# A change to a kernel

A Trainium2 kernel in raw Bass. Each change is traced through the code before it is run; then its result is given, and at the end why.

## The inputs

From the reference program:

~~~python
kernel_name = 'mk_adaln_ffn_d1_seqx_r4_ea4fd5'
_drawn_inputs = setup_inputs
def setup_inputs(seed: int=0):
    np.random.seed(seed)
    _w = jnp.asarray
    def _rec_inputs():
        import jax
        import jax.numpy as jnp
        _rk = jax.random.key(seed)
        x = -0.000125 + 0.9999 * jax.random.normal(jax.random.fold_in(_rk, 1), (32, 64, 1024), jnp.float32)
        _lenS = 64 - jax.random.randint(jax.random.fold_in(_rk, 7), (32,), 0, max(1, 64 // 4) + 1, jnp.int32)
        _lenS2 = 64 - jax.random.randint(jax.random.fold_in(_rk, 8), (32,), 0, max(1, 64 // 4) + 1, jnp.int32)
        itok_B_0_7 = jax.random.randint(jax.random.fold_in(_rk, 11), (32,), 0, 8, jnp.int32)
        return (x, itok_B_0_7)
    x, itok_B_0_7 = _rec_inputs()
    def _L0_cond_setup():
        import jax, jax.numpy as jnp
        import numpy as np
        TOP_K = 2
        LANG_BIAS = 5.0
        SCALING = 32.0 / 16.0
        LANGUAGE_PAD_ID = -1
        key = jax.random.key(seed)
        ks = jax.random.split(key, 6)
        B, T, D, O, E, R = (4, 512, 1024, 1024, 8, 16)
        x = jax.random.normal(ks[0], (B, T, D), dtype=jnp.float32)
        language_ids = jax.random.randint(ks[1], (B,), 0, E).astype(jnp.int64)
        W = jax.random.normal(ks[2], (O, D), dtype=jnp.float32) * (1.0 / np.sqrt(D))
        Wr = jax.random.normal(ks[3], (E, D), dtype=jnp.float32) * (1.0 / np.sqrt(D))
        A = jax.random.normal(ks[4], (E, R, D), dtype=jnp.float32) * (1.0 / np.sqrt(D))
        Bm = jax.random.normal(ks[5], (O, R), dtype=jnp.float32) * 0.0
        Bm = jnp.broadcast_to(Bm, (E, O, R)) + jax.random.normal(ks[5], (E, O, R), dtype=jnp.float32) * 0.02
        return {'x': x, 'language_ids': language_ids, 'W': W, 'Wr': Wr, 'A': A, 'B': Bm}
    _L0_cond_all = _L0_cond_setup()
    _L0_cond_in = {k: v for k, v in _L0_cond_all.items() if k in ('W', 'Wr', 'A', 'B')}
    del _L0_cond_all
    def _L0_ffn_setup():
        import jax, jax.numpy as jnp
        import numpy as np
        OUT, IN, RANK = (1024, 1024, 256)
        B, T = (4, 1024)
        key = jax.random.key(seed)
        kx, ku, ks, kv = jax.random.split(key, 4)
        x = jax.random.normal(kx, (B, T, IN), dtype=jnp.float32)
        U = jax.random.normal(ku, (OUT, RANK), dtype=jnp.float32) / np.sqrt(OUT)
        S = jax.random.uniform(ks, (RANK,), dtype=jnp.float32, minval=0.1, maxval=10.0)
        S = jnp.sort(S)[::-1]
        V = jax.random.normal(kv, (IN, RANK), dtype=jnp.float32) / np.sqrt(IN)
        return {'x': x, 'U': U, 'S': S, 'V': V}
    _L0_ffn_all = _L0_ffn_setup()
    _L0_ffn_in = {k: v for k, v in _L0_ffn_all.items() if k in ('U', 'S', 'V')}
    del _L0_ffn_all
    return {'x': x, 'itok_B_0_7': itok_B_0_7, 'L0_cond_W': _L0_cond_in['W'], 'L0_cond_Wr': _L0_cond_in['Wr'], 'L0_cond_A': _L0_cond_in['A'], 'L0_cond_B': _L0_cond_in['B'], 'L0_ffn_U': _L0_ffn_in['U'], 'L0_ffn_S': _L0_ffn_in['S'], 'L0_ffn_V': _L0_ffn_in['V']}
def setup_inputs(seed=0):
    import zlib
    import numpy as np
    out = dict(_drawn_inputs(seed))
    spreads = {}
    factors = {'L0_cond_Wr': 4.052}
    for name, (base, spread) in spreads.items():
        noise = np.random.default_rng([zlib.crc32(name.encode()), seed]).standard_normal(out[name].shape)
        drawn = base * np.exp(spread * noise) if base else spread * noise
        out[name] = jnp.asarray(drawn.astype(out[name].dtype))
    for name, factor in factors.items():
        out[name] = (out[name] * factor).astype(out[name].dtype)
    return out
~~~

## The kernel

This version passes the check below. Parts that the changes do not touch are left out, as marked.

~~~python
from contextlib import ExitStack
import concourse.bass as bass
from concourse import mybir
F32 = mybir.dt.float32
F32R = mybir.dt.float32r
I32 = mybir.dt.int32
U32 = mybir.dt.uint32
ALU = mybir.AluOpType
ACT = mybir.ActivationFunctionType
LANG_BIAS = 5.0
SCALING = 32.0 / 16.0
def adaln_ffn(nc, xt, x, ids, VW, W, AW, B, U, S, out):
    P = 128
    TILES, _, DC, _ = xt.shape
    D = DC * P
    E = 8
    ER = AW.shape[2] - E
    R = ER // E
    OC, _, HQ = W.shape
    O = OC * P
    RANK = U.shape[1] * P
    MC = RANK // P
    BANK = 512
    HALF = D // BANK
    CPB = BANK // P
    LOG = ER
    Z0 = ER + E
    COLS = ER + E + RANK
    TCOLS = ER + E + P
    MH = HQ // P
    WRING = 4
    XTR = 4
    XR = 6
    GATE_STEPS = 7
    FINS = 4
# ... lines 36 to 38 left out
    with ExitStack() as ctx:
        def sb(name, shape, dt):
            return ctx.enter_context(nc.sbuf_tensor(name, shape, dt))
        def bank(name):
            return ctx.enter_context(nc.psum_tensor(name, [P, BANK], F32))
        def sem(name):
            return ctx.enter_context(nc.semaphore(name))
        x_all = sb("x_all", [P, XR, D], F32)
        xt_raw = sb("xt_raw", [P, XTR, DC, P], F32)
        xT_hi = sb("xT_hi", [P, XTR, DC, P], F32R)
        xT_lo = sb("xT_lo", [P, XTR, DC, P], F32R)
# ... lines 50 to 63 left out
        bv_hi = sb("bv_hi", [P, RANK], F32R)
        bv_lo = sb("bv_lo", [P, RANK], F32R)
        ident = sb("ident", [P, P], F32)
# ... lines 67 to 81 left out
        gh = sb("gh", [P, 2, ER], F32)
        ghT_hi = sb("ghT_hi", [P, 2 * P], F32R)
        ghT_lo = sb("ghT_lo", [P, 2 * P], F32R)
        z_sb = sb("z_sb", [P, 2, P], F32)
        zs = sb("zs", [P, 5, P], F32)
        zh = w_hi[:, :, :].rearrange("p c n -> p (c n)")[:, 0:2 * 7 * P].rearrange("p (q j n) -> p q j n", q=2, j=7)
        zl = w_lo[:, :, :].rearrange("p c n -> p (c n)")[:, 0:2 * 7 * P].rearrange("p (q j n) -> p q j n", q=2, j=7)
        w_flat = w_raw[:, :, :].rearrange("p c n -> p (c n)")
        b_raw = w_flat[:, 0:OC * ER].rearrange("p (c n) -> p c n", c=OC)
        u_raw = w_flat[:, OC * ER:OC * ER + MC * O].rearrange("p (m o) -> p m o", m=MC)
        y = vw_raw[:, :, :].rearrange("p c n -> p (c n)")[:, 0:MC * O].rearrange("p (m o) -> p m o", m=MC)
        tsum = vw_raw[:, :, :].rearrange("p c n -> p (c n)")[:, MC * O:2 * MC * O].rearrange("p (j n) -> p j n", n=BANK)
        ups = vw_raw[:, :, :].rearrange("p c n -> p (c n)")[:, 2 * MC * O:2 * MC * O + 3 * BANK].rearrange(
# ... lines 95 to 97 left out
        pj = [bank("pj0"), bank("pj1")]
        fin = [bank(f"fin{n}") for n in range(FINS)]
        gt = bank("gt")
        zt = bank("zt")
        gt_both = gt[:, 0:2 * P]
        bv_ps = gt[:, RANK:2 * RANK]
        zt_v = zt[:, :].rearrange("p (m t n) -> p m t n", m=MC, t=2)
        vw_load = [sem(f"vw_load{k}") for k in range(OC)]
        vw_rest_load = sem("vw_rest_load")
        w_load = [sem(f"w_load{k}") for k in range(OC)]
# ... lines 108 to 135 left out
        bv_lo_done = sem("bv_lo_done")
        xt_hi = sem("xt_hi")
        xt_lo = sem("xt_lo")
# ... lines 139 to 142 left out
        exp_done = sem("exp_done")
        gh_done = sem("gh_done")
        gt_done = sem("gt_done")
        gt_hi = sem("gt_hi")
        gt_lo = sem("gt_lo")
        z_copied = sem("z_copied")
        zt_done = sem("zt_done")
        x22_copied = sem("x22_copied")
        sums_done = sem("sums_done")
        za_hi = sem("za_hi")
        za_lo = sem("za_lo")
        zb_hi = sem("zb_hi")
        zb_lo = sem("zb_lo")
# ... lines 156 to 165 left out
        LAST = TILES - 1
        PAIRS = TILES // 2
        LAG = 4
        PRODS = 7
        READS = 6
        ADDS = 3
        bank_a, bank_b, bank_c, bank_d = fin
        def w_chunk(i):
            return vw_raw[:, i // 2, RANK:RANK + HQ] if i % 2 == 0 else w_raw[:, i // 2, :]
        block = ctx.enter_context(nc.Block())
        @block.sync
        def _(sp):
            def load_w(k):
                sp.dma_start(w_raw[:, k, :], W[k, :, :]).then_inc(w_load[k], 16)
            def load_xt(t):
                if t >= XTR:
                    sp.wait_ge(xt_lo, t - XTR + 1)
                sp.dma_start(xt_raw[:, t % XTR, :, :], xt[t, :, :, :]).then_inc(xt_load[t % XTR], 16)
            def load_x(t):
                if t >= XR:
                    sp.wait_ge(stored[t % XR], 16 * (t // XR))
                sp.dma_start(x_all[:, t % XR, :], x_v[t, :, :]).then_inc(x_load[t % XR], 16)
            def store_pair(p):
                sp.wait_ge(fin_read, READS * p + 6)
                sp.dma_start(out_v[2 * p, :, :], x_all[:, (2 * p) % XR, :]).then_inc(stored[(2 * p) % XR], 16)
                sp.wait_ge(side_add, ADDS * p + 3)
                sp.dma_start(out_v[2 * p + 1, :, :], x_all[:, (2 * p + 1) % XR, :]).then_inc(stored[(2 * p + 1) % XR], 16)
# ... lines 193 to 208 left out
            for t in range(1, XTR):
                load_xt(t)
            sp.dma_start(s_col[:, :], S).then_inc(s_load, 16)
            sp.wait_ge(w_lo_done, 12)
            sp.dma_start(u_raw, U).then_inc(u_load, 16)
            load_xt(XTR)
            for t in range(LAG):
                load_x(t)
            load_xt(XTR + 1)
            for t in range(LAG, XR):
                load_x(t)
            for p in range(1, PAIRS):
                if 2 * p + XTR < TILES:
                    load_xt(2 * p + XTR)
                    load_xt(2 * p + 1 + XTR)
                if 2 * p >= XR:
                    load_x(2 * p)
                    load_x(2 * p + 1)
                if p >= 2:
                    store_pair(p - 2)
            p = PAIRS - 2
            sp.wait_ge(fin_read, READS * p + 4)
            sp.dma_start(out_v[2 * p, :, 0:BANK], x_all[:, (2 * p) % XR, 0:BANK]).then_inc(stored[(2 * p) % XR], 16)
            sp.wait_ge(fin_read, READS * p + 5)
            sp.wait_ge(side_add, ADDS * p + 3)
            sp.dma_start(out_v[2 * p + 1, :, :], x_all[:, (2 * p + 1) % XR, :]).then_inc(stored[(2 * p + 1) % XR], 16)
            sp.wait_ge(fin_read, READS * p + 6)
            sp.dma_start(out_v[2 * p, :, BANK:D], x_all[:, (2 * p) % XR, BANK:D]).then_inc(stored[(2 * p) % XR], 16)
            for n in range(5):
                t, lo, hi = ((LAST - 1, 0, BANK), (LAST - 1, BANK, D), (LAST, 0, BANK),
# ... lines 239 to 245 left out
        def _(pool):
            nc.gpsimd.memset(zeros[:, :].bitcast(F32), 0.0).then_inc(const, 1)
            nc.gpsimd.memset(ident[:, :], 0.0).then_inc(const, 1)
            pool.wait_ge(const, 2)
            nc.gpsimd.affine_select(out=ident[:, :], in_=ident[:, :], compare_op=ALU.not_equal, fill=1.0,
                                    base=0, pattern=[[-1, P]], channel_multiplier=1).then_inc(const, 1)
            for e in range(E):
                nc.gpsimd.memset(iota_e[:, e:e + 1], float(e)).then_inc(const, 1)
            def split_x(t):
                pool.wait_ge(xt_hi, t + 1)
                nc.gpsimd.tensor_sub(xT_lo[:, t % XTR, :, :], xt_raw[:, t % XTR, :, :],
                                     xT_hi[:, t % XTR, :, :].bitcast(F32)).then_inc(xt_lo, 1)
            def make_tsum(j):
                if j == 1:
                    pool.wait_ge(tsum_done, 1)
                if j == 3:
                    pool.wait_ge(tsum_done, 2)
                a, b = ((y[:, 0, BANK:], y[:, 0, 0:BANK]), (y[:, 1, BANK:], tsum[:, 0, :]),
                        (y[:, 1, BANK:], y[:, 0, BANK:]), (y[:, 1, 0:BANK], tsum[:, 1, :]))[j]
                nc.gpsimd.tensor_sub(tsum[:, j, :], a, b).then_inc(tsum_done, 1)
            def side(t, n, j):
                cols = slice(n * BANK, (n + 1) * BANK)
                pool.wait_ge(x_load[t % XR], 16 * (t // XR + 1))
                nc.gpsimd.tensor_add(x_all[:, t % XR, cols], x_all[:, t % XR, cols], ups[:, j, :]).then_inc(side_add, 1)
            def sides(p):
                pool.wait_ge(fin_read, READS * p + 1)
                side(2 * p + 1, 0, 1)
                side(2 * p, 1, 1)
                pool.wait_ge(fin_read, READS * p + 3)
                side(2 * p + 1, 1, 2)
            split_x(0)
            pool.wait_ge(w_lo_done, 2 * OC)
            split_x(1)
            split_x(2)
            split_x(3)
            pool.wait_ge(y_done, MC)
            make_tsum(0)
            make_tsum(1)
            pool.wait_ge(gh_done, 2)
            make_tsum(2)
            make_tsum(3)
# ... lines 287 to 300 left out
        def _(pe):
            def triple(dst, l_hi, l_lo, r_hi, r_lo, first, last, shared=False):
                nc.tensor.matmul(dst, l_hi, r_hi, start=first, stop=False, skip_group_check=shared)
                nc.tensor.matmul(dst, l_hi, r_lo, start=False, stop=False, skip_group_check=shared)
                return nc.tensor.matmul(dst, l_lo, r_hi, start=False, stop=last, skip_group_check=shared)
            def p_dst(h, m):
                j = MH * h + m
                return fin[j // 2][:, RANK * (j % 2):RANK * (j % 2 + 1)]
# ... lines 309 to 330 left out
            def p_chunk(i):
# ... lines 332 to 335 left out
                for m in range(MH):
# ... lines 337 to 339 left out
                    if k == OC - 1 and m % 2 == 1:
                        last.then_inc(p_ready, 1)
                if k < OC - 1:
                    last.then_inc(w_used, 1)
            def project(t):
                q, r = t % 2, t % XTR
                pe.wait_ge(xt_lo, t + 1)
                if t >= 2:
                    pe.wait_ge(gh_done, t - 1)
                    pe.wait_ge(z_copied, t - 1)
                for k in range(DC):
                    if t == 0 and k == 0:
                        pe.wait_ge(aw_lo, 1)
                    if t == 0 and k % 2 == 0:
                        pe.wait_ge(p_lo, k // 2 + 1)
                    last = triple(pj[q][:, 0:TCOLS], xT_hi[:, r, k, :], xT_lo[:, r, k, :],
                                  proj_hi[:, k, 0:TCOLS], proj_lo[:, k, 0:TCOLS], k == 0, k == DC - 1)
                    if t >= 2 and t % 2 == 0 and k == MH:
                        mix(t // 2 - 1)
                last.then_inc(pj_done, 1)
            def half_t(p):
                r = (2 * p) % XTR
                dst = zt_v[:, 1, :, :]
                for k in range(DC):
                    last = triple(dst, proj_hi[:, k, TCOLS:COLS], proj_lo[:, k, TCOLS:COLS],
                                  xT_hi[:, r:r + 2, k, :], xT_lo[:, r:r + 2, k, :], k == 0, False, shared=True)
                    if k == MH + 1:
                        pe.wait_ge(z_copied, 2 * p + 2)
                        for t in range(2):
                            nc.tensor.matmul(zt_v[:, 0, t, :], z_sb[:, t, :], ident[:, :], start=False, stop=False,
                                             is_transpose=True, skip_group_check=True)
                last.then_inc(xt_used, 1)
            def zt_free(p):
                pe.wait_ge(za_lo, p)
                pe.wait_ge(sums_done, 4 * p)
            def transpose_gh(p):
                pe.wait_ge(gh_done, 2 * p + 2)
                if p >= 1:
                    pe.wait_ge(gt_lo, p)
                for t in range(2):
                    last = nc.tensor.transpose(gt[:, t * P:(t + 1) * P], gh[:, t, :], ident[:, :])
                last.then_inc(gt_done, 1)
            def mix(p):
                if p == 0:
                    pe.wait_ge(bv_lo_done, 1)
                pe.wait_ge(gt_lo, p + 1)
                for m in range(MC):
                    cols = slice(m * P, (m + 1) * P)
                    last = triple(zt[:, 2 * m * P:2 * (m + 1) * P], bv_hi[:, cols], bv_lo[:, cols],
                                  ghT_hi[:, :], ghT_lo[:, :], False, True, shared=True)
                last.then_inc(zt_done, 1)
            def product(p, dst, x, y_hi, y_lo, first, last):
                q = p % 2
                triple(dst[:, :], zh[:, q, x, :], zl[:, q, x, :], y_hi, y_lo, first, last, shared=True).then_inc(prod, 1)
            def us(m, n):
                cols = slice(n * BANK, (n + 1) * BANK)
                return us_hi[:, m, cols], us_lo[:, m, cols]
            def t_of(j):
                return th[:, j, :], tl[:, j, :]
            def free_bank(p, read_count):
                if p >= 1:
                    pe.wait_ge(fin_read, READS * (p - 1) + read_count)
            def p1(p):
                pe.wait_ge(za_lo, p + 1)
                if p == 0:
                    pe.wait_ge(us_lo_done, 1)
                free_bank(p, 4)
                product(p, bank_a, 0, *us(0, 0), True, False)
            def p6(p):
                pe.wait_ge(zb_lo, p + 1)
                if p == 0:
                    pe.wait_ge(tl_done, 1)
                free_bank(p, 1)
                product(p, bank_b, 4, *t_of(1), True, True)
            def p7(p):
# ... lines 415 to 418 left out
            def p5(p):
                free_bank(p, 6)
                product(p, bank_d, 3, *t_of(0), True, False)
            def p2(p):
                if p == 0:
                    pe.wait_ge(us_lo_done, MC)
                pe.wait_ge(u_copied, p + 1)
                product(p, bank_a, 1, *us(1, 0), False, True)
            def p4(p):
                pe.wait_ge(fin_read, READS * p + 2)
                product(p, bank_c, 2, *t_of(3), False, True)
            def p3(p):
                pe.wait_ge(fin_read, READS * p + 3)
                product(p, bank_d, 6, *us(1, 1), False, True)
# ... lines 433 to 438 left out
            def second_part(p):
                p4(p)
                p3(p)
            def expand(q, dst, x, lo, hi):
                for m in range(MC):
                    last = triple(dst[:, 0:hi - lo], zh[:, q, x + m, :], zl[:, q, x + m, :],
                                  us_hi[:, m, lo:hi], us_lo[:, m, lo:hi], m == 0, m == MC - 1)
                last.then_inc(end_prod, 1)
# ... lines 447 to 466 left out
            for p in range(1, PAIRS):
# ... lines 468 to 472 left out
                    second_part(p - 2)
                zt_free(p)
                half_t(p)
                transpose_gh(p)
            p = PAIRS - 2
            q = (PAIRS - 1) % 2
            p1(p)
# ... lines 480 to 482 left out
            p5(p)
            p2(p)
            second_part(p)
            pe.wait_ge(za_lo, PAIRS)
            expand(q, bank_b, 0, 0, BANK)
            pe.wait_ge(fin_read, READS * p + 4)
            expand(q, bank_a, 0, BANK, D)
            pe.wait_ge(zb_lo, PAIRS)
            pe.wait_ge(fin_read, READS * p + 5)
            expand(q, bank_c, MC, 0, BANK)
# ... lines 493 to 497 left out
        def _(act):
# ... lines 499 to 516 left out
            def split_x(t):
                act.wait_ge(xt_load[t % XTR], 16 * (t // XTR + 1))
                if t >= XTR:
                    act.wait_ge(xt_used, (t - XTR) // 2 + 1)
                nc.scalar.copy(xT_hi[:, t % XTR, :, :], xt_raw[:, t % XTR, :, :]).then_inc(xt_hi, 1)
            def split_us(m):
                nc.scalar.copy(us_hi[:, m, :], y[:, m, :]).then_inc(us_hi_done, 1)
            def make_y(m):
                nc.scalar.activation(y[:, m, :], u_raw[:, m, :], ACT.Copy, scale=s_col[:, m:m + 1]).then_inc(y_done, 1)
            def split_t(b):
                act.wait_ge(tsum_done, 2 * b + 2)
                nc.scalar.copy(th[:, 2 * b:2 * b + 2, :], tsum[:, 2 * b:2 * b + 2, :]).then_inc(th_done, 1)
            def zh_free(p):
                if p >= 2:
                    act.wait_ge(prod, PRODS * (p - 1))
            def split_za(p):
                act.wait_ge(zt_done, p + 1)
                zh_free(p)
                nc.scalar.copy(zh[:, p % 2, 0:MC, :], zt_v[:, :, 0, :]).then_inc(za_hi, 1)
            def split_zb_plain(p):
                act.wait_ge(za_lo, p + 1)
                nc.scalar.copy(zh[:, p % 2, MC:2 * MC, :], zt_v[:, :, 1, :]).then_inc(zb_hi, 1)
            def copy_x22(p):
                if p >= 1:
                    act.wait_ge(zb_lo, p)
                nc.scalar.copy(zs[:, 0, :], zt_v[:, 1, 1, :]).then_inc(x22_copied, 1)
            def split_zb(p):
                act.wait_ge(sums_done, 4 * p + 4)
                nc.scalar.copy(zh[:, p % 2, 2:7, :], zs[:, :, :]).then_inc(zb_hi, 1)
            def copy_u(p):
                act.wait_ge(prod, PRODS * p + 1)
                if p >= 1:
                    act.wait_ge(fin_read, READS * (p - 1) + 1)
                nc.scalar.copy(ups[:, 0, :], bank_a[:, :]).then_inc(u_copied, 1)
            def split_gh(p):
                act.wait_ge(gt_done, p + 1)
                nc.scalar.copy(ghT_hi[:, :], gt_both).then_inc(gt_hi, 1)
            def copy_z(t):
                act.wait_ge(gate_step, GATE_STEPS * t + 1)
                nc.scalar.copy(z_sb[:, t % 2, :], pj[t % 2][:, Z0:TCOLS]).then_inc(z_copied, 1)
            def exp_top(s):
                act.wait_ge(dtop_ready, s + 1)
                nc.scalar.activation(etop[:, :], dtop[:, :], ACT.Exp, accum_out=esum[:, :]).then_inc(exp_done, 1)
            def pair(p):
                if p < PAIRS - 1:
                    split_x(2 * p + 2)
                split_za(p - 1)
                copy_x22(p - 1)
                copy_u(p - 2)
                copy_z(2 * p)
                exp_top(2 * p)
                split_zb(p - 1)
                if p < PAIRS - 1:
                    split_x(2 * p + 3)
                copy_z(2 * p + 1)
                exp_top(2 * p + 1)
                split_gh(p)
            first = RANK + P
            act.dma_start(vw_raw[:, 0, first:], VW[0, :, first:]).then_inc(vw_rest_load, 16)
            act.dma_start(vw_raw[:, 1, :], VW[1, :, :]).then_inc(vw_load[1], 16)
            act.wait_ge(const, 3 + E)
            nc.scalar.activation(esum[:, :], iota_e[:, 0:1], ACT.Exp).then_inc(act_warm, 1)
            act.wait_ge(act_warm, 1)
            for i in range(2 * OC):
                if i % 2 == 0:
# ... lines 582 to 605 left out
            act.wait_ge(bv_done, 1)
            nc.scalar.activation(bv_hi[:, :], bv_ps, ACT.Copy, scale=SCALING).then_inc(bv_hi_done, 1)
            split_t(0)
            copy_z(1)
            exp_top(1)
            act.wait_ge(y_done, 2)
            split_us(1)
            split_gh(0)
            split_x(4)
            split_za(0)
            copy_x22(0)
            split_t(1)
            copy_z(2)
            exp_top(2)
            split_zb(0)
            copy_z(3)
            exp_top(3)
            split_x(5)
            split_gh(1)
            for p in range(2, PAIRS):
                pair(p)
            copy_u(PAIRS - 2)
# ... lines 628 to 630 left out
        def _(dve):
# ... lines 632 to 645 left out
            def split_us(m):
                dve.wait_ge(us_hi_done, m + 1)
                nc.vector.tensor_sub(us_lo[:, m, :], y[:, m, :], us_hi[:, m, :].bitcast(F32)).then_inc(us_lo_done, 1)
# ... lines 649 to 658 left out
            def gates_top(s):
                q = s % 2
                n = GATE_STEPS * s
                dve.wait_ge(pj_done, s + 1)
                nc.vector.scalar_tensor_tensor(logit[:, :], target[:, s, :], LANG_BIAS, pj[q][:, LOG:LOG + E],
                                               ALU.mult, ALU.add).then_inc(gate_step, 1)
                nc.vector.drain()
                nc.vector.max(top[:, :], logit[:, :]).then_inc(gate_step, 1)
                nc.vector.drain()
                nc.vector.tensor_scalar(dtop[:, :], top[:, 0:2], top[:, 0:1], None, ALU.subtract).then_inc(dtop_ready, 1)
                nc.vector.max_index(top_i[:, :], top[:, :], logit[:, :]).then_inc(gate_step, 1)
                dve.wait_ge(gate_step, n + 3)
                nc.vector.tensor_tensor(chosen[:, :, :],
                                        iota_e[:, :].rearrange("p (o e) -> p o e", o=1).to_broadcast([P, 2, E]),
                                        top_i[:, 0:2].rearrange("p (j o) -> p j o", o=1).to_broadcast([P, 2, E]),
                                        ALU.is_equal).then_inc(gate_step, 1)
            def gates_apply(s):
                q = s % 2
                n = GATE_STEPS * s
                dve.wait_ge(exp_done, s + 1)
                nc.vector.reciprocal(rsum[:, :], esum[:, :]).then_inc(gate_step, 1)
                dve.wait_ge(gate_step, n + 4)
                nc.vector.tensor_tensor(pick[:, :, :], chosen[:, :, :],
                                        etop[:, :].rearrange("p (j o) -> p j o", o=1).to_broadcast([P, 2, E]),
                                        ALU.mult).then_inc(gate_step, 1)
                dve.wait_ge(gate_step, n + 6)
                nc.vector.tensor_add(gate[:, :], pick[:, 0, :], pick[:, 1, :]).then_inc(gate_step, 1)
                dve.wait_ge(gate_step, n + 7)
                nc.vector.scalar_tensor_tensor(gh[:, q, :].rearrange("p (e r) -> p e r", e=E),
                                               pj[q][:, 0:ER].rearrange("p (e r) -> p e r", e=E), rsum[:, :],
                                               gate[:, :].rearrange("p (e o) -> p e o", o=1).to_broadcast([P, E, R]),
                                               ALU.mult, ALU.mult).then_inc(gh_done, 1)
            def split_gh(p):
                dve.wait_ge(gt_hi, p + 1)
                nc.vector.tensor_sub(ghT_lo[:, :], gt_both, ghT_hi[:, :].bitcast(F32)).then_inc(gt_lo, 1)
            def split_t(b):
                dve.wait_ge(th_done, b + 1)
                nc.vector.tensor_sub(tl[:, 2 * b:2 * b + 2, :], tsum[:, 2 * b:2 * b + 2, :],
                                     th[:, 2 * b:2 * b + 2, :].bitcast(F32)).then_inc(tl_done, 1)
            def split_za(p):
                dve.wait_ge(za_hi, p + 1)
                if p < PAIRS - 1:
                    dve.wait_ge(x22_copied, p + 1)
                nc.vector.tensor_sub(zl[:, p % 2, 0:MC, :], zt_v[:, :, 0, :],
                                     zh[:, p % 2, 0:MC, :].bitcast(F32)).then_inc(za_lo, 1)
            def split_zb_plain(p):
                dve.wait_ge(zb_hi, p + 1)
                nc.vector.tensor_sub(zl[:, p % 2, MC:2 * MC, :], zt_v[:, :, 1, :],
                                     zh[:, p % 2, MC:2 * MC, :].bitcast(F32)).then_inc(zb_lo, 1)
            def sums(p):
                n = 4 * p
                nc.vector.tensor_add(zs[:, 1, :], zt_v[:, 0, 1, :], zs[:, 0, :]).then_inc(sums_done, 1)
                dve.wait_ge(sums_done, n + 1)
                nc.vector.tensor_sub(zs[:, 2, :], zs[:, 1, :], zt_v[:, 0, 0, :]).then_inc(sums_done, 1)
                dve.wait_ge(sums_done, n + 2)
                nc.vector.tensor_sub(zs[:, 3, :], zs[:, 0, :], zs[:, 2, :]).then_inc(sums_done, 1)
                nc.vector.tensor_sub(zs[:, 4, :], zt_v[:, 1, 0, :], zs[:, 2, :]).then_inc(sums_done, 1)
            def split_zb(p):
                dve.wait_ge(zb_hi, p + 1)
                nc.vector.tensor_sub(zl[:, p % 2, 2:7, :], zs[:, :, :],
                                     zh[:, p % 2, 2:7, :].bitcast(F32)).then_inc(zb_lo, 1)
            def up(p, j):
                if j == 1:
                    dve.wait_ge(u_copied, p + 1)
                dve.wait_ge(prod, PRODS * p + j + 1)
                if p >= 1:
                    dve.wait_ge(side_add, ADDS * (p - 1) + 1 + j)
                if j == 2:
                    dve.wait_ge(fin_read, READS * p + 1)
                nc.vector.tensor_add(ups[:, j, :], (bank_b if j == 1 else bank_c)[:, :], ups[:, j - 1, :]).then_inc(fin_read, 1)
            def residual(p, src, after, t, n):
                cols = slice(n * BANK, (n + 1) * BANK)
# ... lines 731 to 733 left out
            def xb1(p):
                residual(p, bank_d, 4, 2 * p + 1, 1)
            def xa0(p):
                residual(p, bank_a, 5, 2 * p, 0)
            def xb0(p):
                dve.wait_ge(side_add, ADDS * p + 1)
                residual(p, bank_c, 6, 2 * p + 1, 0)
            def xa1(p):
                dve.wait_ge(side_add, ADDS * p + 2)
                residual(p, bank_d, 7, 2 * p, 1)
            def residual_end(n, src, t, lo, hi):
                dve.wait_ge(x_load[t % XR], 16 * (t // XR + 1))
                dve.wait_ge(end_prod, n + 1)
                nc.vector.tensor_add(x_all[:, t % XR, lo:hi], src[:, 0:hi - lo], x_all[:, t % XR, lo:hi]).then_inc(end_read, 1)
            def pair_2():
                split_zb(0)
                split_us(1)
                split_za(1)
                up(0, 1)
                up(0, 2)
                sums(1)
                gates_top(4)
                gates_apply(4)
                xb1(0)
                xa0(0)
                gates_top(5)
                gates_apply(5)
                xb0(0)
                xa1(0)
                split_gh(2)
            def pair(p):
                split_zb(p - 2)
                split_za(p - 1)
                sums(p - 1)
                gates_top(2 * p)
                gates_apply(2 * p)
                up(p - 2, 1)
                up(p - 2, 2)
                xb1(p - 2)
                xa0(p - 2)
                gates_top(2 * p + 1)
                gates_apply(2 * p + 1)
                xb0(p - 2)
                xa1(p - 2)
                if p == PAIRS - 1:
                    split_zb(p - 1)
                split_gh(p)
            dve.wait_ge(vw_load[0], 16)
            nc.vector.tensor_copy(w_hi[:, 0, 0:P], w_chunk(0)[:, 0:P]).then_inc(w_first_hi, 1)
            for i in range(2 * OC):
# ... lines 784 to 801 left out
            nc.vector.scalar_tensor_tensor(bv_lo[:, :], bv_ps, SCALING, bv_hi[:, :].bitcast(F32),
                                           ALU.mult, ALU.subtract).then_inc(bv_lo_done, 1)
            split_us(0)
            gates_top(1)
            gates_apply(1)
            split_gh(0)
            split_t(0)
            split_za(0)
            sums(0)
            gates_top(2)
            gates_apply(2)
            gates_top(3)
            gates_apply(3)
            split_t(1)
            split_gh(1)
            pair_2()
            for p in range(3, PAIRS):
                pair(p)
# ... lines 820 to 833 left out
def kernel(**inputs):
# ... lines 835 to 837 left out
    P = 128
    x = np.ascontiguousarray(inputs["x"])
    NB, SEQ, D = x.shape
    TILES, DC = NB * SEQ // P, D // P
    A, Wr, B, U, S, V = (np.asarray(inputs[n]) for n in
                         ("L0_cond_A", "L0_cond_Wr", "L0_cond_B", "L0_ffn_U", "L0_ffn_S", "L0_ffn_V"))
    E, R, _ = A.shape
    O, RANK = V.shape
    OC = O // P
    W = np.asarray(inputs["L0_cond_W"]).reshape(P, OC, D)
# ... lines 848 to 861 left out
    for name, a in laid.items():
        a = np.ascontiguousarray(a)
        arrays["in_" + name] = a
        args.append(nc.dram_tensor("in_" + name, a.shape, mybir.dt.from_np(a.dtype), kind="ExternalInput").ap())
    out = nc.dram_tensor("out", x.shape, F32, kind="ExternalOutput")
# ... lines 867 to 870 left out
~~~

## The check

Each version is built for the chip and then run in the instruction-level simulator with its race detector on. The run must end, and the outputs must be finite and agree with the reference within bounds. A version can fail by a data race, a semaphore race, a deadlock, NaN or inf, wrong values, a read of memory that it has not written, or a refusal by the build. The simulator fills memory that was never written with NaN and refuses most reads of bytes that still belong to an earlier tile.

## Change 1, to the kernel above

~~~diff
--- before.py
+++ after.py
@@ -83,11 +83,13 @@
         ghT_hi = sb("ghT_hi", [P, 2 * P], F32R)
         ghT_lo = sb("ghT_lo", [P, 2 * P], F32R)
         z_sb = sb("z_sb", [P, 2, P], F32)
-        zs = sb("zs", [P, 5, P], F32)
         zh = w_hi[:, :, :].rearrange("p c n -> p (c n)")[:, 0:2 * 7 * P].rearrange("p (q j n) -> p q j n", q=2, j=7)
         zl = w_lo[:, :, :].rearrange("p c n -> p (c n)")[:, 0:2 * 7 * P].rearrange("p (q j n) -> p q j n", q=2, j=7)
         w_flat = w_raw[:, :, :].rearrange("p c n -> p (c n)")
         b_raw = w_flat[:, 0:OC * ER].rearrange("p (c n) -> p c n", c=OC)
+        zs = w_flat[:, 0:8 * P].rearrange("p (j n) -> p j n", n=P)
+        blk = w_flat[:, 8 * P:16 * P].rearrange("p (q m n) -> p q m n", q=2, m=4)
+        tr = w_flat[:, 16 * P:24 * P].rearrange("p (q m n) -> p q m n", q=2, m=4)
         u_raw = w_flat[:, OC * ER:OC * ER + MC * O].rearrange("p (m o) -> p m o", m=MC)
         y = vw_raw[:, :, :].rearrange("p c n -> p (c n)")[:, 0:MC * O].rearrange("p (m o) -> p m o", m=MC)
         tsum = vw_raw[:, :, :].rearrange("p c n -> p (c n)")[:, MC * O:2 * MC * O].rearrange("p (j n) -> p j n", n=BANK)
@@ -99,9 +101,9 @@
         fin = [bank(f"fin{n}") for n in range(FINS)]
         gt = bank("gt")
         zt = bank("zt")
-        gt_both = gt[:, 0:2 * P]
         bv_ps = gt[:, RANK:2 * RANK]
-        zt_v = zt[:, :].rearrange("p (m t n) -> p m t n", m=MC, t=2)
+        zt_bank = [zt, gt]
+        zt_v = [b[:, :].rearrange("p (m t n) -> p m t n", m=MC, t=2) for b in zt_bank]
         vw_load = [sem(f"vw_load{k}") for k in range(OC)]
         vw_rest_load = sem("vw_rest_load")
         w_load = [sem(f"w_load{k}") for k in range(OC)]
@@ -143,11 +145,16 @@
         exp_done = sem("exp_done")
         gh_done = sem("gh_done")
         gt_done = sem("gt_done")
+        blk_done = sem("blk_done")
+        tr_load = sem("tr_load")
+        tr_diag = sem("tr_diag")
         gt_hi = sem("gt_hi")
         gt_lo = sem("gt_lo")
         z_copied = sem("z_copied")
         zt_done = sem("zt_done")
-        x22_copied = sem("x22_copied")
+        z_half_copied = sem("z_half_copied")
+        zb_copied = sem("zb_copied")
+        z0_done = sem("z0_done")
         sums_done = sem("sums_done")
         za_hi = sem("za_hi")
         za_lo = sem("za_lo")
@@ -166,6 +173,9 @@
         LAST = TILES - 1
         PAIRS = TILES // 2
         LAG = 4
+        SQ = 32
+        SQS = P // SQ
+        MOVES = 16 * SQS * (SQS - 1)
         PRODS = 7
         READS = 6
         ADDS = 3
@@ -217,6 +227,13 @@
             load_xt(XTR + 1)
             for t in range(LAG, XR):
                 load_x(t)
+            def move_blocks(p):
+                sp.wait_ge(blk_done, 3 * p)
+                for i in range(SQS):
+                    for j in range(SQS):
+                        if i != j:
+                            sp.dma_start(tr[SQ * j:SQ * (j + 1), p % 2, :, SQ * i:SQ * (i + 1)],
+                                         blk[SQ * i:SQ * (i + 1), p % 2, :, SQ * j:SQ * (j + 1)]).then_inc(tr_load, 16)
             for p in range(1, PAIRS):
                 if 2 * p + XTR < TILES:
                     load_xt(2 * p + XTR)
@@ -224,6 +241,8 @@
                 if 2 * p >= XR:
                     load_x(2 * p)
                     load_x(2 * p + 1)
+                if p < PAIRS - 1:
+                    move_blocks(p)
                 if p >= 2:
                     store_pair(p - 2)
             p = PAIRS - 2
@@ -255,6 +274,13 @@
                 pool.wait_ge(xt_hi, t + 1)
                 nc.gpsimd.tensor_sub(xT_lo[:, t % XTR, :, :], xt_raw[:, t % XTR, :, :],
                                      xT_hi[:, t % XTR, :, :].bitcast(F32)).then_inc(xt_lo, 1)
+            def split_x_half(t, h):
+                pool.wait_ge(xt_hi, t + 1)
+                ks = slice(h * MH, (h + 1) * MH)
+                op = nc.gpsimd.tensor_sub(xT_lo[:, t % XTR, ks, :], xt_raw[:, t % XTR, ks, :],
+                                          xT_hi[:, t % XTR, ks, :].bitcast(F32))
+                if h == 1:
+                    op.then_inc(xt_lo, 1)
             def make_tsum(j):
                 if j == 1:
                     pool.wait_ge(tsum_done, 1)
@@ -273,7 +299,8 @@
                 side(2 * p, 1, 1)
                 pool.wait_ge(fin_read, READS * p + 3)
                 side(2 * p + 1, 1, 2)
-            split_x(0)
+            split_x_half(0, 0)
+            split_x_half(0, 1)
             pool.wait_ge(w_lo_done, 2 * OC)
             split_x(1)
             split_x(2)
@@ -346,6 +373,7 @@
                 pe.wait_ge(xt_lo, t + 1)
                 if t >= 2:
                     pe.wait_ge(gh_done, t - 1)
+                if 2 <= t < 4:
                     pe.wait_ge(z_copied, t - 1)
                 for k in range(DC):
                     if t == 0 and k == 0:
@@ -354,30 +382,37 @@
                         pe.wait_ge(p_lo, k // 2 + 1)
                     last = triple(pj[q][:, 0:TCOLS], xT_hi[:, r, k, :], xT_lo[:, r, k, :],
                                   proj_hi[:, k, 0:TCOLS], proj_lo[:, k, 0:TCOLS], k == 0, k == DC - 1)
-                    if t >= 2 and t % 2 == 0 and k == MH:
+                    if t == 2 and k == MH:
+                        mix(0)
+                    if t >= 5 and t % 2 == 1 and k == MH:
                         mix(t // 2 - 1)
                 last.then_inc(pj_done, 1)
             def half_t(p):
                 r = (2 * p) % XTR
-                dst = zt_v[:, 1, :, :]
+                dst = zt_v[p % 2][:, 1, :, :]
                 for k in range(DC):
                     last = triple(dst, proj_hi[:, k, TCOLS:COLS], proj_lo[:, k, TCOLS:COLS],
                                   xT_hi[:, r:r + 2, k, :], xT_lo[:, r:r + 2, k, :], k == 0, False, shared=True)
-                    if k == MH + 1:
-                        pe.wait_ge(z_copied, 2 * p + 2)
+                    if k == MH + 1 and (p == 0 or p == PAIRS - 1):
+                        pe.wait_ge(z_copied, 2 if p == 0 else 4)
                         for t in range(2):
-                            nc.tensor.matmul(zt_v[:, 0, t, :], z_sb[:, t, :], ident[:, :], start=False, stop=False,
+                            nc.tensor.matmul(zt_v[p % 2][:, 0, t, :], z_sb[:, t, :], ident[:, :], start=False, stop=False,
                                              is_transpose=True, skip_group_check=True)
                 last.then_inc(xt_used, 1)
             def zt_free(p):
-                pe.wait_ge(za_lo, p)
-                pe.wait_ge(sums_done, 4 * p)
+                if p == 1:
+                    pe.wait_ge(bv_lo_done, 1)
+                if p == 2:
+                    pe.wait_ge(za_lo, 1)
+                if p >= 2:
+                    pe.wait_ge(sums_done, 4 * (p - 1))
+                if p >= 3:
+                    pe.wait_ge(z_half_copied, p - 2)
             def transpose_gh(p):
+                dst = gt if p == 0 else pj[0]
                 pe.wait_ge(gh_done, 2 * p + 2)
-                if p >= 1:
-                    pe.wait_ge(gt_lo, p)
                 for t in range(2):
-                    last = nc.tensor.transpose(gt[:, t * P:(t + 1) * P], gh[:, t, :], ident[:, :])
+                    last = nc.tensor.transpose(dst[:, t * P:(t + 1) * P], gh[:, t, :], ident[:, :])
                 last.then_inc(gt_done, 1)
             def mix(p):
                 if p == 0:
@@ -385,7 +420,7 @@
                 pe.wait_ge(gt_lo, p + 1)
                 for m in range(MC):
                     cols = slice(m * P, (m + 1) * P)
-                    last = triple(zt[:, 2 * m * P:2 * (m + 1) * P], bv_hi[:, cols], bv_lo[:, cols],
+                    last = triple(zt_bank[p % 2][:, 2 * m * P:2 * (m + 1) * P], bv_hi[:, cols], bv_lo[:, cols],
                                   ghT_hi[:, :], ghT_lo[:, :], False, True, shared=True)
                 last.then_inc(zt_done, 1)
             def product(p, dst, x, y_hi, y_lo, first, last):
@@ -400,14 +435,16 @@
                 if p >= 1:
                     pe.wait_ge(fin_read, READS * (p - 1) + read_count)
             def p1(p):
-                pe.wait_ge(za_lo, p + 1)
                 if p == 0:
+                    pe.wait_ge(za_lo, 1)
                     pe.wait_ge(us_lo_done, 1)
+                else:
+                    pe.wait_ge(zb_lo, p + 1)
                 free_bank(p, 4)
                 product(p, bank_a, 0, *us(0, 0), True, False)
             def p6(p):
-                pe.wait_ge(zb_lo, p + 1)
                 if p == 0:
+                    pe.wait_ge(zb_lo, 1)
                     pe.wait_ge(tl_done, 1)
                 free_bank(p, 1)
                 product(p, bank_b, 4, *t_of(1), True, True)
@@ -473,7 +510,7 @@
                     second_part(p - 2)
                 zt_free(p)
                 half_t(p)
-                transpose_gh(p)
+            transpose_gh(PAIRS - 1)
             p = PAIRS - 2
             q = (PAIRS - 1) % 2
             p1(p)
@@ -483,7 +520,7 @@
             p5(p)
             p2(p)
             second_part(p)
-            pe.wait_ge(za_lo, PAIRS)
+            pe.wait_ge(za_lo, 2)
             expand(q, bank_b, 0, 0, BANK)
             pe.wait_ge(fin_read, READS * p + 4)
             expand(q, bank_a, 0, BANK, D)
@@ -532,25 +569,38 @@
             def split_za(p):
                 act.wait_ge(zt_done, p + 1)
                 zh_free(p)
-                nc.scalar.copy(zh[:, p % 2, 0:MC, :], zt_v[:, :, 0, :]).then_inc(za_hi, 1)
+                nc.scalar.copy(zh[:, p % 2, 0:MC, :], zt_v[p % 2][:, :, 0, :]).then_inc(za_hi, 1)
             def split_zb_plain(p):
-                act.wait_ge(za_lo, p + 1)
-                nc.scalar.copy(zh[:, p % 2, MC:2 * MC, :], zt_v[:, :, 1, :]).then_inc(zb_hi, 1)
-            def copy_x22(p):
-                if p >= 1:
-                    act.wait_ge(zb_lo, p)
-                nc.scalar.copy(zs[:, 0, :], zt_v[:, 1, 1, :]).then_inc(x22_copied, 1)
+                act.wait_ge(za_lo, 2)
+                nc.scalar.copy(zh[:, p % 2, MC:2 * MC, :], zt_v[p % 2][:, :, 1, :]).then_inc(zb_hi, 1)
+            def copy_half(p):
+                act.wait_ge(zt_done, p + 1)
+                act.wait_ge(zb_lo, p)
+                nc.scalar.copy(zs[:, 1:3, :], zt_v[p % 2][:, 1, :, :]).then_inc(z_half_copied, 1)
             def split_zb(p):
                 act.wait_ge(sums_done, 4 * p + 4)
-                nc.scalar.copy(zh[:, p % 2, 2:7, :], zs[:, :, :]).then_inc(zb_hi, 1)
+                if p == 0:
+                    nc.scalar.copy(zh[:, 0, 2:7, :], zs[:, 2:7, :]).then_inc(zb_hi, 1)
+                else:
+                    zh_free(p)
+                    nc.scalar.copy(zh[:, p % 2, :, :], zs[:, 0:7, :]).then_inc(zb_hi, 1)
+            def split_gh_moved(p):
+                act.wait_ge(tr_load, MOVES * p)
+                act.wait_ge(tr_diag, SQS * p)
+                nc.scalar.copy(ghT_hi[:, :], tr[:, p % 2, 0:2, :]).then_inc(gt_hi, 1)
+            def move_diagonal(p):
+                act.wait_ge(blk_done, 3 * p)
+                for i in range(SQS):
+                    rows = slice(SQ * i, SQ * (i + 1))
+                    nc.scalar.copy(tr[rows, p % 2, :, rows], blk[rows, p % 2, :, rows]).then_inc(tr_diag, 1)
             def copy_u(p):
                 act.wait_ge(prod, PRODS * p + 1)
                 if p >= 1:
                     act.wait_ge(fin_read, READS * (p - 1) + 1)
                 nc.scalar.copy(ups[:, 0, :], bank_a[:, :]).then_inc(u_copied, 1)
             def split_gh(p):
-                act.wait_ge(gt_done, p + 1)
-                nc.scalar.copy(ghT_hi[:, :], gt_both).then_inc(gt_hi, 1)
+                act.wait_ge(gt_done, 1 if p == 0 else 2)
+                nc.scalar.copy(ghT_hi[:, :], (gt if p == 0 else pj[0])[:, 0:2 * P]).then_inc(gt_hi, 1)
             def copy_z(t):
                 act.wait_ge(gate_step, GATE_STEPS * t + 1)
                 nc.scalar.copy(z_sb[:, t % 2, :], pj[t % 2][:, Z0:TCOLS]).then_inc(z_copied, 1)
@@ -560,17 +610,25 @@
             def pair(p):
                 if p < PAIRS - 1:
                     split_x(2 * p + 2)
-                split_za(p - 1)
-                copy_x22(p - 1)
                 copy_u(p - 2)
-                copy_z(2 * p)
+                if p == 2:
+                    split_gh_moved(1)
+                if p == PAIRS - 1:
+                    copy_z(2 * p)
                 exp_top(2 * p)
-                split_zb(p - 1)
                 if p < PAIRS - 1:
                     split_x(2 * p + 3)
-                copy_z(2 * p + 1)
+                if p >= 3:
+                    split_gh_moved(p - 1)
+                copy_half(p - 1)
+                split_zb(p - 1)
+                if p == PAIRS - 1:
+                    copy_z(2 * p + 1)
                 exp_top(2 * p + 1)
-                split_gh(p)
+                if p < PAIRS - 1:
+                    move_diagonal(p)
+                else:
+                    split_gh(p)
             first = RANK + P
             act.dma_start(vw_raw[:, 0, first:], VW[0, :, first:]).then_inc(vw_rest_load, 16)
             act.dma_start(vw_raw[:, 1, :], VW[1, :, :]).then_inc(vw_load[1], 16)
@@ -613,15 +671,13 @@
             split_gh(0)
             split_x(4)
             split_za(0)
-            copy_x22(0)
+            nc.scalar.copy(zs[:, 2, :], zt_v[0][:, 1, 1, :]).then_inc(zb_copied, 1)
             split_t(1)
-            copy_z(2)
             exp_top(2)
             split_zb(0)
-            copy_z(3)
             exp_top(3)
+            move_diagonal(1)
             split_x(5)
-            split_gh(1)
             for p in range(2, PAIRS):
                 pair(p)
             copy_u(PAIRS - 2)
@@ -672,6 +728,11 @@
                                         iota_e[:, :].rearrange("p (o e) -> p o e", o=1).to_broadcast([P, 2, E]),
                                         top_i[:, 0:2].rearrange("p (j o) -> p j o", o=1).to_broadcast([P, 2, E]),
                                         ALU.is_equal).then_inc(gate_step, 1)
+            def turn_z(t):
+                nc.vector.transpose(blk[:, (t // 2) % 2, 2 + t % 2, :], pj[t % 2][:, Z0:TCOLS]).then_inc(blk_done, 1)
+            def turn_gh(p):
+                dve.wait_ge(gh_done, 2 * p + 2)
+                nc.vector.transpose(blk[:, p % 2, 0:2, :], gh[:, :, :]).then_inc(blk_done, 1)
             def gates_apply(s):
                 q = s % 2
                 n = GATE_STEPS * s
@@ -690,33 +751,52 @@
                                                ALU.mult, ALU.mult).then_inc(gh_done, 1)
             def split_gh(p):
                 dve.wait_ge(gt_hi, p + 1)
-                nc.vector.tensor_sub(ghT_lo[:, :], gt_both, ghT_hi[:, :].bitcast(F32)).then_inc(gt_lo, 1)
+                nc.vector.tensor_sub(ghT_lo[:, :], (gt if p == 0 else pj[0])[:, 0:2 * P],
+                                     ghT_hi[:, :].bitcast(F32)).then_inc(gt_lo, 1)
+            def split_gh_moved(p):
+                dve.wait_ge(gt_hi, p + 1)
+                nc.vector.tensor_sub(ghT_lo[:, :].rearrange("p (t n) -> p t n", t=2), tr[:, p % 2, 0:2, :],
+                                     ghT_hi[:, :].bitcast(F32).rearrange("p (t n) -> p t n", t=2)).then_inc(gt_lo, 1)
             def split_t(b):
                 dve.wait_ge(th_done, b + 1)
                 nc.vector.tensor_sub(tl[:, 2 * b:2 * b + 2, :], tsum[:, 2 * b:2 * b + 2, :],
                                      th[:, 2 * b:2 * b + 2, :].bitcast(F32)).then_inc(tl_done, 1)
             def split_za(p):
-                dve.wait_ge(za_hi, p + 1)
-                if p < PAIRS - 1:
-                    dve.wait_ge(x22_copied, p + 1)
-                nc.vector.tensor_sub(zl[:, p % 2, 0:MC, :], zt_v[:, :, 0, :],
+                dve.wait_ge(za_hi, 1 if p == 0 else 2)
+                if p == 0:
+                    dve.wait_ge(zb_copied, 1)
+                nc.vector.tensor_sub(zl[:, p % 2, 0:MC, :], zt_v[p % 2][:, :, 0, :],
                                      zh[:, p % 2, 0:MC, :].bitcast(F32)).then_inc(za_lo, 1)
             def split_zb_plain(p):
                 dve.wait_ge(zb_hi, p + 1)
-                nc.vector.tensor_sub(zl[:, p % 2, MC:2 * MC, :], zt_v[:, :, 1, :],
+                nc.vector.tensor_sub(zl[:, p % 2, MC:2 * MC, :], zt_v[p % 2][:, :, 1, :],
                                      zh[:, p % 2, MC:2 * MC, :].bitcast(F32)).then_inc(zb_lo, 1)
+            def sums_first():
+                nc.vector.tensor_add(zs[:, 3, :], zt_v[0][:, 0, 1, :], zs[:, 2, :]).then_inc(sums_done, 1)
+                dve.wait_ge(sums_done, 1)
+                nc.vector.tensor_sub(zs[:, 4, :], zs[:, 3, :], zt_v[0][:, 0, 0, :]).then_inc(sums_done, 1)
+                dve.wait_ge(sums_done, 2)
+                nc.vector.tensor_sub(zs[:, 5, :], zs[:, 2, :], zs[:, 4, :]).then_inc(sums_done, 1)
+                nc.vector.tensor_sub(zs[:, 6, :], zt_v[0][:, 1, 0, :], zs[:, 4, :]).then_inc(sums_done, 1)
             def sums(p):
                 n = 4 * p
-                nc.vector.tensor_add(zs[:, 1, :], zt_v[:, 0, 1, :], zs[:, 0, :]).then_inc(sums_done, 1)
+                dve.wait_ge(zt_done, p + 1)
+                dve.wait_ge(tr_load, MOVES * p)
+                dve.wait_ge(tr_diag, SQS * p)
+                dve.wait_ge(z_half_copied, p)
+                nc.vector.tensor_add(zs[:, 0:8:7, :], zt_v[p % 2][:, 0, :, :], tr[:, p % 2, 2:4, :]).then_inc(z0_done, 1)
+                dve.wait_ge(z0_done, p)
+                nc.vector.tensor_add(zs[:, 3, :], zs[:, 7, :], zs[:, 2, :]).then_inc(sums_done, 1)
                 dve.wait_ge(sums_done, n + 1)
-                nc.vector.tensor_sub(zs[:, 2, :], zs[:, 1, :], zt_v[:, 0, 0, :]).then_inc(sums_done, 1)
+                nc.vector.tensor_sub(zs[:, 4, :], zs[:, 3, :], zs[:, 0, :]).then_inc(sums_done, 1)
                 dve.wait_ge(sums_done, n + 2)
-                nc.vector.tensor_sub(zs[:, 3, :], zs[:, 0, :], zs[:, 2, :]).then_inc(sums_done, 1)
-                nc.vector.tensor_sub(zs[:, 4, :], zt_v[:, 1, 0, :], zs[:, 2, :]).then_inc(sums_done, 1)
+                nc.vector.tensor_sub(zs[:, 5, :], zs[:, 2, :], zs[:, 4, :]).then_inc(sums_done, 1)
+                nc.vector.tensor_sub(zs[:, 6, :], zs[:, 1, :], zs[:, 4, :]).then_inc(sums_done, 1)
             def split_zb(p):
                 dve.wait_ge(zb_hi, p + 1)
-                nc.vector.tensor_sub(zl[:, p % 2, 2:7, :], zs[:, :, :],
-                                     zh[:, p % 2, 2:7, :].bitcast(F32)).then_inc(zb_lo, 1)
+                first = 2 if p == 0 else 0
+                nc.vector.tensor_sub(zl[:, p % 2, first:7, :], zs[:, first:7, :],
+                                     zh[:, p % 2, first:7, :].bitcast(F32)).then_inc(zb_lo, 1)
             def up(p, j):
                 if j == 1:
                     dve.wait_ge(u_copied, p + 1)
@@ -745,39 +825,45 @@
                 dve.wait_ge(x_load[t % XR], 16 * (t // XR + 1))
                 dve.wait_ge(end_prod, n + 1)
                 nc.vector.tensor_add(x_all[:, t % XR, lo:hi], src[:, 0:hi - lo], x_all[:, t % XR, lo:hi]).then_inc(end_read, 1)
+            def gates(t):
+                gates_top(t)
+                if 2 <= t < TILES - 2:
+                    turn_z(t)
+                gates_apply(t)
             def pair_2():
                 split_zb(0)
                 split_us(1)
-                split_za(1)
                 up(0, 1)
                 up(0, 2)
+                split_gh_moved(1)
+                xb1(0)
+                gates(4)
                 sums(1)
-                gates_top(4)
-                gates_apply(4)
-                xb1(0)
+                gates(5)
+                turn_gh(2)
                 xa0(0)
-                gates_top(5)
-                gates_apply(5)
                 xb0(0)
                 xa1(0)
-                split_gh(2)
+                split_zb(1)
             def pair(p):
-                split_zb(p - 2)
-                split_za(p - 1)
-                sums(p - 1)
-                gates_top(2 * p)
-                gates_apply(2 * p)
+                gates(2 * p)
                 up(p - 2, 1)
                 up(p - 2, 2)
+                split_gh_moved(p - 1)
                 xb1(p - 2)
                 xa0(p - 2)
-                gates_top(2 * p + 1)
-                gates_apply(2 * p + 1)
-                xb0(p - 2)
-                xa1(p - 2)
-                if p == PAIRS - 1:
+                sums(p - 1)
+                gates(2 * p + 1)
+                if p < PAIRS - 1:
+                    turn_gh(p)
+                    xb0(p - 2)
+                    xa1(p - 2)
                     split_zb(p - 1)
-                split_gh(p)
+                else:
+                    split_zb(p - 1)
+                    xb0(p - 2)
+                    xa1(p - 2)
+                    split_gh(p)
             dve.wait_ge(vw_load[0], 16)
             nc.vector.tensor_copy(w_hi[:, 0, 0:P], w_chunk(0)[:, 0:P]).then_inc(w_first_hi, 1)
             for i in range(2 * OC):
@@ -807,13 +893,11 @@
             split_gh(0)
             split_t(0)
             split_za(0)
-            sums(0)
-            gates_top(2)
-            gates_apply(2)
-            gates_top(3)
-            gates_apply(3)
+            sums_first()
+            gates(2)
+            gates(3)
+            turn_gh(1)
             split_t(1)
-            split_gh(1)
             pair_2()
             for p in range(3, PAIRS):
                 pair(p)
~~~

### Trace

1. Hunks in order.
- `zs` moves from its own tile to `w_flat[:, 0:8P]`; new `blk` (8P:16P) and `tr` (16P:24P) alias `u_raw`.
- `gt_both` goes; `zt_bank = [zt, gt]` and `zt_v` becomes a list by `p % 2`.
- Semaphores: `blk_done`, `tr_load`, `tr_diag`, `z_half_copied`, `zb_copied`, `z0_done` added; `x22_copied` dropped.
- SP: `move_blocks(p)`, 12 DMAs for p=1..6.
- Pool: `split_x(0)` in two halves, one increment.
- PE: `project` drops the `z_copied` wait for t>=4; `mix` moves to odd t; `half_t` transposes z only for p=0 and 7; `zt_free` and `p1` waits change; `transpose_gh` only for 0 and 7, the latter into `pj[0]`.
- ACT: `copy_half`, `split_gh_moved`, `move_diagonal`, reordered `pair`.
- DVE: `turn_z`, `turn_gh`, `sums_first`, new `sums`, reordered pairs.

2. Sizes: TILES=16, PAIRS=8, ER=128, MC=2, OC=8, O=1024. `b_raw` is columns 0:1024 and `u_raw` 1024:3072. So `zs` covers `b_raw`, `blk` covers u row 0 and `tr` u row 1. Who still reads those bytes? `make_y` on ACT reads `u_raw`; ACT's `wait_ge(y_done, 2)` precedes `split_za(0)`, whose `za_hi` DVE awaits before `turn_z(2)`. DVE's first `blk` write is ordered. `tr` is written after `blk_done`, later still. `zs[2]` is first written by ACT after `bv_done`. The readers of `b_raw` sit in left-out lines; the product `bv_ps` depends on them, and `bv_done` follows it.

3. Does the block transpose assemble correctly? The Trainium skill's VectorE page says DVE transposes 32x32 blocks independently. Block (i,j) of `blk` is the input's (i,j) transposed; the DMA sends `blk[32i.., 32j..]` to `tr[32j.., 32i..]`, and `move_diagonal` copies i=j. All 16 blocks of all four 128-column planes are covered. Planes 0:2 hold gh, 2:4 hold z of t even and odd. Every byte of a `tr` slot is written before use. The source of `turn_z` is PSUM, which VectorE may read; output is fp32 SBUF.

4. Counts. `blk_done`: two `turn_z` (t=2..13) and one `turn_gh` per p=1..6, so 3p. `MOVES` = 16·4·3 = 192, from 12 DMAs of 16. `tr_diag` rises 4 per p = `SQS * p`. `gt_hi`: split_gh(0), moved 1..6, split_gh(7) gives 8; DVE waits p+1. `gt_done` reaches 2. `za` reaches 2. `z_copied` is 1, 2 then 3, 4 for t=14, 15. `sums_done` is 4 from `sums_first`, then 4 per `sums`. `z0_done` and `z_half_copied` equal p. `zb_hi` reaches 7 from `split_zb`; the closing calls of the last pair are left out.

5. Can pair p+1's DMAs fill `tr_load` before pair p's have landed? The DMA page warns of just this. The DMAs of p+1 need `blk_done` 3(p+1), raised last by `turn_gh(p+1)`. In DVE order `sums(p)`, with `wait_ge(tr_load, MOVES * p)`, comes before `turn_gh(p+1)`: in `pair_2`, sums(1) then turn_gh(2); in `pair(3)`, sums(2) then turn_gh(3). So all 192 have landed before any later increment.

6. Slot reuse of `blk` and `tr`. `turn_z(6)` writes slot 1 in pair(3); slot 1's DMA and diagonal reads ended before sums(1), which awaits both. `tr[1]` is rewritten for p=3 after blk_done 9; its DVE readers, split_gh_moved(1) and sums(1), come earlier in DVE order, and ACT's read is awaited through `gt_hi`. Ordered.

7. `ghT_hi` is rewritten by `split_gh_moved(p)` while `mix(p-1)` may still read it? The old code had `gt_done`. Now ACT waits `tr_load`, which follows `turn_gh(p)`, which follows `gates(2p+1)` and `pj_done` 2p+2, raised by project(2p+1). `mix(p-1)` runs inside that project at k=4 (t=5 gives mix(1), t=15 mix(6); mix(0) is in project(2)). So the reads are over.

8. PSUM banks. `half_t(1)` clears gt: `bv_lo_done` is awaited, and mix(0) already awaited `gt_lo` 1. `half_t(2)` on zt awaits `za_lo` 1 and sums_done 4; the ACT read behind `zb_copied` was awaited by DVE's `split_za(0)`. `half_t(3)` on gt awaits sums_done 8 (sums(1)) and z_half_copied 1. `half_t(7)` awaits 24 and 5: sums(5) and copy_half(5). ACT's `copy_half(p)` and DVE's `sums(p)` read one bank, ordered by `z_half_copied`. `half_t` starts with start=True, clearing the bank's bits; `mix` with first=False then overwrites half 0 and accumulates afterwards. With no z transpose there, z is added in `sums`.

9. `pj` reuse without `z_copied`: project(4) needs gh_done 3. `turn_z(2)` precedes `gates_apply(2)` on DVE's FIFO, so its read is over. ACT no longer reads pj for t=2..13. `transpose_gh(7)` overwrites `pj[0]` after gh_done 16 and after half_t(7)'s z_copied 4. `copy_z(14)` follows the DVE read through `gate_step` and precedes exp_top(14), so ACT and DVE do not meet in the bank.

10. Values of `sums`. `zs[:, 0:8:7]` is rows 0 and 7: x11 and x12 with z added. Row 1 and 2 are the other half, t=0 and 1. Row 3 = 7+2, 4 = 3-0, 5 = 2-4, 6 = 1-4. The old `zs[j]` went to `zh[j+2]`; now `zs[j]` goes to `zh[j]`. The same seven operands. One PSUM input only. For same-engine reads, `z0_done` and `sums_done` are waited.

11. `zs` reuse: `copy_half(p)` awaits zb_lo p, so split_zb(p-1)'s DVE read is over; DVE's writes follow its own `zb_hi` wait. `zh`: `split_zb(p)` uses `zh_free`; p1 awaits zb_lo p+1, which covers rows 0:7. The last pair's `split_za(7)` uses prod 42.

12. Deadlock, middle trip p=3. ACT: split_x(8), copy_u(1), exp_top(6), split_x(9), split_gh_moved(2), copy_half(2), split_zb(2), exp_top(7), move_diagonal(3). DVE: gates(6), ups, split_gh_moved(2), xb1, xa0, sums(2), gates(7), turn_gh(3). copy_half(2) needs mix(2) in project(7), which needs gt_lo 3, given before sums. split_zb(2) needs sums_done 12, given before gates(7) asks for exp_top(7). p1(1) needs zb_lo 2, at pair_2's end. No cycle. The exact PE loop order (`first_part`) is left out.
SP at p=3 waits for blk_done 9 with xt 10, 11 and x 6, 7 already issued; nothing before turn_gh(3) needs later loads.
Pair 7: split_zb(6) precedes xb0(5); half_t(7) awaits copy_z(15), which needs only project(15). No cycle shows.

13. `split_x_half(0, 0)` has no increment; does xt_lo 1 cover it? The GPSIMD page makes each core take instructions in turn, and the second half completes only when all cores are done, so the first is done too.

14. No fault was found. The riskiest access is the 12-DMA write of `tr` with one shared semaphore, closed by `dve.wait_ge(tr_load, MOVES * p)` in `sums` before the next `turn_gh`. Remaining doubt lies in left-out tails and in the builder's view of the 3-D `transpose`. The forecast is a pass.

Verdict before the run: it passes the check (chance of passing: 77 in 100).

### Result

The version passed the check. It also gave the right result on a Trainium2 chip.

## Why change 1 passed

A near version deadlocked:

~~~text
DeadlockException: Deadlock detected!
simulate(): machine quiescent with 43 timeline(s) still parked — deadlock:
  core 0 I-110: parked on SemWait { wait: SyncWait { sync_type: semaphore, id: 168, ant_name: Some("blk_done"), wait_mode: sem_ge_imm, wait_value: Some(6), wait_reg: None }, receive_overhead_ns: 0 }
  core 0 I-1696: parked on SemWait { wait: SyncWait { sync_type: semaphore, id: 164, ant_name: Some("dtop_ready"), wait_mode: sem_ge_imm, wait_value: Some(5), wait_reg: None }, receive_overhead_ns: 8 }
[cut]
~~~

From that version to this one:

~~~diff
--- before.py
+++ after.py
@@ -612,4 +612,6 @@
                     split_x(2 * p + 2)
                 copy_u(p - 2)
+                if p == 2:
+                    split_gh_moved(1)
                 if p == PAIRS - 1:
                     copy_z(2 * p)
@@ -617,5 +619,6 @@
                 if p < PAIRS - 1:
                     split_x(2 * p + 3)
-                split_gh_moved(p - 1)
+                if p >= 3:
+                    split_gh_moved(p - 1)
                 copy_half(p - 1)
                 split_zb(p - 1)
~~~

The easiest place to break is pair 2, where DVE's order differs from later pairs. `pair_2` runs `split_gh_moved(1)`, which waits for `gt_hi` 2, before `gates(4)`. On ACT, `exp_top(4)` waits for `dtop_ready` 5, which only `gates(4)` raises. So ACT must issue its own `split_gh_moved(1)` first, and `if p == 2:` / `split_gh_moved(1)` ahead of `exp_top` does that. Its inputs are `tr_load` 192, raised by SP's `move_blocks(1)` once `turn_gh(1)` has run, and `tr_diag` 4, raised by `move_diagonal(1)`; neither needs anything from pair 2.

The near version had `split_gh_moved(p - 1)` after `exp_top(2 * p)` for every pair. ACT then parks on `dtop_ready` 5, which is I-1696. DVE cannot pass its wait for `gt_hi` 2, since only the ACT copy behind `exp_top(4)` raises it; no DVE line is among those shown of the message. `gates(4)` and `turn_gh(2)` never run, so `blk_done` stays below 6, and I-110, SP's `move_blocks(2)`, parks. From `pair(3)` on, DVE runs `gates(2 * p)` before `split_gh_moved(p - 1)`, so the later ACT place is safe there.

The rule comes from the code: two in-order queues deadlock when each waits for what the other raises only behind its own wait.

The trace in hindsight. The forecast was right, but step 12 cleared deadlock from p=3 and the end, and never ran p=2, the pair with its own order and the `if p == 2:` branch. The cycle there was left untested.

Step 12 is false in "copy_z(15), which needs only project(15)": it waits for `gate_step` 106, raised by DVE's `gates_top(15)`, and stands behind `split_zb(6)` on ACT, hence behind `sums(6)`. No cycle follows, since `sums(6)` needs only `mix(6)` inside project(15), `copy_half(6)`, which stands ahead of `split_zb(6)` on ACT, and earlier work.

Step 5's count of 192 per pair and its order before the next `turn_gh` hold. The pass settles the builder's view of the 3-D `transpose`, and that the left-out PE order and tails fit.

To carry over. When work moves between in-order engine queues and one loop trip has its own order on one engine, as `pair_2` has, write both queues out for that trip and check every cross wait, not only for a regular middle trip.
